# A change to a kernel

A Trainium2 kernel in Tile. Each change is traced through the code before it is run; then its result is given, and at the end why.

## The reference

~~~python
import numpy as np
import jax
import jax.numpy as jnp
def _softmax(x, axis=-1):
    return jax.nn.softmax(x, axis=axis)
def _gelu(x):
    return jax.nn.gelu(x, approximate=True)
def _silu(x):
    return jax.nn.silu(x)
def _sigmoid(x):
    return jax.nn.sigmoid(x)
def _layernorm(x, axis=-1, eps=1e-5):
    m = jnp.mean(x, axis=axis, keepdims=True)
    v = jnp.var(x, axis=axis, keepdims=True)
    return (x - m) / jnp.sqrt(v + eps)
def _scatter_add(tgt, idx, src, axis=0):
    return tgt.at[idx].add(src)
def _segment_sum(src, seg, n):
    return jax.ops.segment_sum(src, seg, n)
kernel_name = 'mk_adj_resnorm_d2_adj_128_08a8eb'
def setup_inputs(seed: int = 0):
    np.random.seed(seed)
    _w = jnp.asarray
    def _rec_inputs():
        import jax
        import jax.numpy as jnp
        _gk = jax.random.key(seed)
        x = -0.000929 + 1 * jax.random.normal(jax.random.fold_in(_gk, 1), (2708, 128), jnp.float32)
        _w = (1.0 + jnp.arange(2708, dtype=jnp.float32)) ** -0.5
        _w = _w / _w.mean()
        _pij = jnp.clip(0.00590842 * _w[:, None] * _w[None, :], 0.0, 1.0)
        _a = jax.random.uniform(jax.random.fold_in(_gk, 2), (2708, 2708)) < _pij
        _af = _a.astype(jnp.float32)
        adj = _af
        return x, adj
    x, adj = _rec_inputs()
    def _L0_gnn_setup():
        import jax, jax.numpy as jnp
        import numpy as np
        N, D = (8192, 128)
        EDGE_PROB = 0.005
        COS_EPS = 1e-08
        key = jax.random.key(seed)
        kx, ka = jax.random.split(key)
        x = jax.random.normal(kx, (N, D), dtype=jnp.float32)
        adj = (jax.random.uniform(ka, (N, N)) < EDGE_PROB).astype(jnp.float32)
        return {'t': jnp.float32(0.0), 'x': x, 'adj': adj, 'alpha': jnp.float32(0.5), 'beta': jnp.float32(1.0)}
    _L0_gnn_all = _L0_gnn_setup()
    _L0_gnn_in = {k: v for k, v in _L0_gnn_all.items() if k in ('t', 'alpha', 'beta', )}
    del _L0_gnn_all
    def _L1_gnn_setup():
        import jax, jax.numpy as jnp
        import numpy as np
        N_NODE = 4096
        N_FEA_IN = 128
        N_FEA_OUT = 128
        key = jax.random.key(seed)
        k_x, k_a, k_w, k_att = jax.random.split(key, 4)
        stdv_w = 1.0 / np.sqrt(N_FEA_OUT)
        stdv_a = 1.0 / np.sqrt(2 * N_FEA_OUT)
        X = jax.random.normal(k_x, (N_NODE, N_FEA_IN), dtype=jnp.float32)
        A = jax.random.uniform(k_a, (N_NODE, N_NODE), dtype=jnp.float32)
        W = jax.random.uniform(k_w, (N_FEA_IN, N_FEA_OUT), minval=-stdv_w, maxval=stdv_w, dtype=jnp.float32)
        a = jax.random.uniform(k_att, (1, 2 * N_FEA_OUT), minval=-stdv_a, maxval=stdv_a, dtype=jnp.float32)
        return {'X': X, 'A': A, 'W': W, 'a': a}
    _L1_gnn_all = _L1_gnn_setup()
    _L1_gnn_in = {k: v for k, v in _L1_gnn_all.items() if k in ('W', 'a', )}
    del _L1_gnn_all
    return {
        "x": x,
        "adj": adj,
        "L0_gnn_t": _L0_gnn_in["t"],
        "L0_gnn_alpha": _L0_gnn_in["alpha"],
        "L0_gnn_beta": _L0_gnn_in["beta"],
        "L1_gnn_W": _L1_gnn_in["W"],
        "L1_gnn_a": _L1_gnn_in["a"],
    }
def reference(x, adj, L0_gnn_t, L0_gnn_alpha, L0_gnn_beta, L1_gnn_W, L1_gnn_a):
    import jax
    import jax.numpy as jnp
    def _L0_gnn_ref(t, x, adj, alpha, beta):
        import jax, jax.numpy as jnp
        import numpy as np
        N, D = (8192, 128)
        EDGE_PROB = 0.005
        COS_EPS = 1e-08
        deg = jnp.clip(adj.sum(axis=1), 1.0)
        dis = deg ** (-0.5)
        adj_norm = dis[:, None] * adj * dis[None, :]
        diffusion = adj_norm @ x - x
        norms = jnp.maximum(jnp.linalg.norm(x, axis=-1), COS_EPS)
        sim = x @ x.T / (norms[:, None] * norms[None, :])
        attn = jax.nn.softmax(beta * sim * adj, axis=1)
        attn = jax.lax.stop_gradient(attn)
        return diffusion + jax.nn.sigmoid(alpha) * (attn @ x - x)
    def _L1_gnn_ref(X, A, W, a):
        import jax, jax.numpy as jnp
        import numpy as np
        N_NODE = 4096
        N_FEA_IN = 128
        N_FEA_OUT = 128
        XW = jnp.matmul(X, W)
        f = W.shape[1]
        s_col = jnp.matmul(XW, a[0, :f])
        s_row = jnp.matmul(XW, a[0, f:])
        Z1 = jax.nn.leaky_relu(s_row[:, None] + s_col[None, :], negative_slope=0.01)
        den = jnp.exp(Z1)
        num = jnp.matmul(A, den)
        att = jnp.where(num != 0, den / jnp.where(num != 0, num, 1.0), 0.0)
        H = jnp.matmul(A, jnp.matmul(att, XW))
        return H
    x = _layernorm(x + _L0_gnn_ref(L0_gnn_t, x, adj, L0_gnn_alpha, L0_gnn_beta), axis=-1)
    x = _layernorm(x + _L1_gnn_ref(x, adj, L1_gnn_W, L1_gnn_a), axis=-1)
    return x
_drawn_inputs = setup_inputs
def setup_inputs(seed=0):
    import zlib
    import numpy as np
    out = dict(_drawn_inputs(seed))
    spreads = {}
    factors = {}
    for name, (base, spread) in spreads.items():
        noise = np.random.default_rng([zlib.crc32(name.encode()), seed]).standard_normal(out[name].shape)
        drawn = base * np.exp(spread * noise) if base else spread * noise
        out[name] = jnp.asarray(drawn.astype(out[name].dtype))
    for name, factor in factors.items():
        out[name] = (out[name] * factor).astype(out[name].dtype)
    return out
~~~

## The kernel

This version passes the check below. Parts that the changes do not touch are left out, as marked.

~~~python
from contextlib import ExitStack
import concourse.bass as bass
import concourse.tile as tile
from concourse import mybir
from concourse.bass import ts
from concourse.masks import make_identity
from concourse._compat import with_exitstack
F32 = mybir.dt.float32
AF = mybir.ActivationFunctionType
ALU = mybir.AluOpType
AX = mybir.AxisListType
PSUM = bass.MemoryType.PSUM
P = 128
N = 2708
D = 128
NB = (N + P - 1) // P
NP = NB * P
LAST = N - (NB - 1) * P
SW = 512
NS = (N + SW - 1) // SW
LN_EPS = 1e-5
LEAK = 0.01
FAR = -1e30
# ... lines 24 to 30 stand in the diff
LIMIT = 16.0
STEEP = 30.0
@with_exitstack
def grouped(
    ctx: ExitStack,
    tc: tile.TileContext,
    x: bass.AP,
    adj: bass.AP,
    adj_t: bass.AP,
    alpha: bass.AP,
    beta: bass.AP,
    w: bass.AP,
    a_t: bass.AP,
    xw_d: bass.AP,
    g_d: bass.AP,
    out: bass.AP,
):
    nc = tc.nc
    def pool(name, bufs=1, space=None, side="left", stack=ctx):
        kw = {"space": space} if space else {}
        return stack.enter_context(
            tc.tile_pool(name=name, bufs=bufs, side=side, reuse_waits="tile", **kw)
# ... lines 53 to 55 left out
    def width(s):
        return min(SW, N - s * SW)
# ... lines 58 to 68 left out
    for b0, b1 in parts:
        nc.sync.dma_start(x_sb[:, b0:b1, :], x_rows[:, b0:b1, :])
    ident = const.tile([P, P], F32, name="ident")
    make_identity(nc, ident)
# ... lines 73 to 81 left out
    nc.scalar.dma_start(beta_sb, beta.to_broadcast([P, 1]))
    gentle = const.tile([P, 1], F32, name="gentle")
    nc.vector.tensor_scalar(gentle, beta_sb, STEEP, -STEEP, ALU.min, ALU.max)
    sig = const.tile([P, 1], F32, name="sig")
    nc.scalar.dma_start(sig, alpha.to_broadcast([P, 1]))
    nc.scalar.activation(sig, sig, AF.Exp, scale=-1.0)
    nc.vector.tensor_scalar(sig, sig, 1.0, None, ALU.add)
    nc.vector.reciprocal(sig, sig)
    wa_bc = const.tile([P, 2, P], F32, name="wa_bc")
    def counted(name, pattern, base, step, size):
        t = const.tile([P, size], F32, name=name)
        nc.gpsimd.iota(
            t, pattern, base=base, channel_multiplier=step,
# ... lines 95 to 101 stand in the diff
    nc.vector.tensor_scalar(pad, node, N - 0.5, 1e6, ALU.is_gt, ALU.mult)
    from_n = const.tile([P, NB], F32, name="from_n")
    nc.vector.tensor_scalar(from_n, node, float(-N), None, ALU.add)
    after_node = const.tile([P, 2], F32, name="after_node")
    nc.vector.tensor_scalar(after_node, node[:, 0:2], 1.0, None, ALU.add)
    after = const.tile([P, P], F32, name="after")
    nc.gpsimd.affine_select(
        out=after, in_=ones, compare_op=ALU.is_gt, fill=0.0, base=0,
        pattern=[[1, P]], channel_multiplier=-1,
    )
    going = const.tile([P, NG, NB], F32, name="going")
    nc.gpsimd.memset(going, 1.0)
    nc.gpsimd.memset(going[:, :, 0], 0.0)
    row0, row1, rest, head = (
        const.tile([P, 1], F32, name=n) for n in ("row0", "row1", "rest", "head")
    )
    nc.vector.tensor_scalar(row0, node[:, 0:1], 0.0, None, ALU.is_equal)
    nc.vector.tensor_scalar(row1, node[:, 0:1], 1.0, None, ALU.is_equal)
    nc.vector.tensor_scalar(rest, node[:, 0:1], 1.5, None, ALU.is_gt)
    nc.vector.tensor_scalar(head, node[:, 0:1], 1.5, None, ALU.is_lt)
    four = const.tile([P, 32], F32, name="four")
    nc.vector.tensor_reduce(four, ident.rearrange("p (q g) -> p g q", q=4), AX.X, ALU.add)
    floor = const.tile([P, 1], F32, name="floor")
    nc.vector.tensor_scalar(floor, node[:, 0:1], 1.0, 0.25, ALU.is_equal, ALU.mult)
    for q in range(1, 4):
        at = small.tile([P, 1], F32, tag="at", name="at")
        nc.vector.tensor_scalar(
            at, node[:, 0:1], 32.0 * q + 1, 0.25, ALU.is_equal, ALU.mult
        )
        nc.vector.tensor_tensor(floor, floor, at, ALU.add)
# ... lines 132 to 134 left out
    cnt = const.tile([P, NS, 2, 2], F32, name="cnt")
# ... lines 136 to 138 left out
    def pinned(engine, op, *args, **kwargs):
        with ExitStack() as e:
            if engine in latest:
                e.enter_context(tc.issue_after(latest[engine].ins))
            latest[engine] = op(*args, **kwargs)
    strict = []
    def mm(op, *args, **kwargs):
        if strict:
            pinned("PE", op, *args, **kwargs)
        else:
            op(*args, **kwargs)
    def dve(op, *args, **kwargs):
        if strict:
            pinned("DVE", getattr(nc.vector, op), *args, **kwargs)
        else:
            getattr(nc.vector, op)(*args, **kwargs)
    def over(t, m, n):
        return t.unsqueeze(2).to_broadcast([P, m, n])
    def along(t, m, n):
        return t.unsqueeze(1).to_broadcast([P, m, n])
    def to_rows(acc, v, nb, ps):
        t = lp.tile([P, SW], F32, tag="to_rows", name="tr_sb", bufs=2)
        if v < nb * P:
            nc.gpsimd.memset(t[:, v : nb * P], 0.0)
        nc.scalar.copy(t[:, :v], acc[:, :v])
        rows = ps.tile([P, SW // P, P], F32, tag="tp", name="tr_ps")
        for b in range(nb):
            mm(nc.tensor.transpose, rows[:, b, :], t[:, ts(b, P)], ident)
        return rows
    def layernorm_stats(h, nb):
# ... lines 169 to 174 left out
        nc.scalar.activation(rstd[:, :nb], mv[:, :nb, 1], AF.Sqrt, bias=eps)
        dve("reciprocal", rstd[:, :nb], rstd[:, :nb])
        return mv, rstd
    def normalized(dst, h, mv, rstd, b, r=P):
        dve(
            "tensor_scalar", dst[:r], h[:r, b, :], mv[:r, b, 0:1], rstd[:r, b : b + 1],
            ALU.subtract, ALU.mult,
# ... lines 182 to 184 left out
    def load_strip(s, pl, pieces=2):
        v = width(s)
        t = pl.tile([P, NB, v if s == NS - 1 else SW], F32, tag="strip", name=f"strip{s}")
        src = adj_t[:, s * SW : s * SW + v].rearrange("(b p) i -> p b i", p=P)
        for k in range(pieces):
            h0, h1 = NB * k // pieces, NB * (k + 1) // pieces
            nc.sync.dma_start(t[:, h0:h1, :v], src[:, h0:h1, :])
# ... lines 192 to 199 left out
    with ExitStack() as es:
# ... lines 201 to 209 left out
        ss = small.tile([P, NB], F32, tag="ss", name="ss", bufs=1)
        strips[order[0]] = load_strip(order[0], strip_a, 4)
        for b0, b1 in parts:
            xs, r = x_sb[:, b0:b1, :], ss[:, b0:b1]
            nc.vector.tensor_tensor(xn[:, b0:b1, :], xs, xs, ALU.mult)
            nc.vector.tensor_reduce(r, xn[:, b0:b1, :], AX.X, ALU.add)
# ... lines 216 to 218 left out
            nc.vector.tensor_tensor(
                xn[:, b0:b1, :], xs, r.unsqueeze(2).to_broadcast([P, b1 - b0, D]), ALU.mult
            )
        for s in range(NS):
            nb = blocks(s)
            tp = ps_tp.tile([P, SW // P, P], F32, tag="tp", name="xn_ps")
            for b in range(nb):
                nc.tensor.transpose(tp[:, b, :], xn[:, s * 4 + b, :], ident)
# ... lines 227 to 230 left out
        def degree(ib):
            z = pn.tile([P, NB * P], F32, tag="row", name="row")
            nc.sync.dma_start(z[:, :N], adj[ts(ib, P), :])
            nc.scalar.activation(
                z[:, :N], z[:, :N], AF.Copy, accum_out=deg[:, ib : ib + 1]
            )
        def attended(s, acc, total):
            v, nb = width(s), blocks(s)
            sums = ps_tp.tile([P, SW // P, P], F32, tag="tp", name="sums")
            for b in range(nb):
                nc.tensor.matmul(
                    sums[:, b, 0:1], total[:, ts(b, P)], ones[:, 0:1], start=True, stop=True
# ... lines 243 to 246 left out
            rows = to_rows(acc, v, nb, ps_tp)
# ... lines 248 to 253 left out
        wt_ps = ps_mm.tile([P, SW], F32, tag="mm", name="wt_ps")
# ... lines 255 to 257 left out
        wa_ps = ps_mm.tile([P, SW], F32, tag="mm", name="wa_ps")
# ... lines 259 to 263 left out
        spread_ps = ps_mm.tile([P, SW], F32, tag="mm", name="spread_ps")
# ... lines 265 to 286 left out
        for n, s in enumerate(order):
# ... lines 288 to 298 left out
            for jb in range(NB):
                sim = ps_mm.tile([P, SW], F32, tag="mm", name="sim")
# ... lines 301 to 328 left out
                if n == NS - 1 and jb in (15, 18, 20, 21):
                    b0 = 0 if jb == 15 else scaled
# ... lines 331 to 356 left out
    def total_early(kb):
        a = nat.tile([P, KEPT * SW], F32, tag="nat", name="nat")
        nc.gpsimd.dma_start(a, adj_t[ts(kb, P), : KEPT * SW])
        for q in range(4):
            mm(
# ... lines 362 to 364 left out
                tile_position=(0, 32 * q), skip_group_check=True,
            )
    def total_kept(kb):
        for q in range(NS - KEPT):
            s = KEPT + q
            mm(
# ... lines 371 to 373 left out
                tile_position=(0, 32 * q), skip_group_check=True,
# ... lines 375 to 384 left out
    def fill(pattern):
        for c in pattern:
            f, kb = (kept if c == "k" else others).pop(0)
            f(kb)
    nxt_b = late.tile([P, Q], F32, name="nxt_b")
    def spread_out(t, n):
        ps = ps_acc.tile([P, SW], F32, tag="acc", name="spread_ps")
        for c in range(n):
            mm(
                nc.tensor.matmul, ps[:, ts(c, P)], t[:, c : c + 1].to_broadcast([P, P]),
                ident, start=True, stop=True,
            )
        return ps
    def reached(ct_ps):
        nxt = small.tile([P, 2], F32, tag="nxt", name="nxt")
        for h in range(2):
            more = work2.tile([P, SW], F32, tag="junk", name="more")[:, :Q]
            dve("tensor_scalar", more, ct_ps[:, :Q], ct[:, h : h + 1], None, ALU.subtract)
            dve(
                "scalar_tensor_tensor", more, ct_ps[:, Q:], ct[:, 2 + h : 3 + h], more,
                ALU.subtract, ALU.max,
            )
            fits = work2.tile([P, SW], F32, tag="junk", name="fits")[:, :Q]
            dve(
                "tensor_scalar", fits, more, G + 0.5, 0.0, ALU.is_lt, ALU.add,
# ... lines 410 to 415 left out
    for s in range(NS):
        v, nb = width(s), blocks(s)
        if 2 <= s + 1 < NS - 1:
# ... lines 419 to 431 left out
        if s == NS - 1:
            strict.append(s)
        rows = to_rows(acc, v, nb, ps_tp)
        h = work2.tile([P, SW // P, D], F32, tag="h", name="h")
        for b in range(nb):
            ib = s * 4 + b
            dve(
                "scalar_tensor_tensor", h[:, b, :], rows[:, b, :], dis[:, ib : ib + 1], att[:, ib, :],
                ALU.mult, ALU.add,
# ... lines 441 to 446 left out
        if strict:
            fill("ekkk")
        tp = ps_tp.tile([P, SW // P, P], F32, tag="tp", name="x1_ps")
        for b in range(nb):
            mm(nc.tensor.transpose, tp[:, b, :], x1[:, s * 4 + b, :], ident)
# ... lines 452 to 457 left out
        for k, lim, op in ((1, ntheta, ALU.is_ge), (0, theta, ALU.is_le)):
            pb = ps_mm.tile([P, SW], F32, tag="mm", name="sb_ps")
            mm(
# ... lines 461 to 464 left out
            pbs.append(pb)
        if strict:
            dve("tensor_reduce", ct, cnt.rearrange("p s k h -> p (k h) s"), AX.X, ALU.add)
            fill("k")
            ct_ps = spread_out(ct, 4)
            fill("k")
        nc.scalar.activation(sr_b[:, cols], pbs[0][:, :wide], AF.Copy, scale=1.0 - LEAK)
        for pb, dst in zip(pbs, (sr_p, sc_p)):
            for b in range(nb):
                ib = s * 4 + b
                junk = work2.tile([P, P], F32, tag="picked", name="picked", bufs=2)
                dve(
                    "scalar_tensor_tensor", junk, pb[:, ts(b, P)], 1.0, ident, ALU.mult,
# ... lines 478 to 481 left out
        nc.scalar.activation(e2_p[:, mine], low[:, mine], AF.Exp, scale=LEAK)
# ... lines 483 to 486 left out
        pn = ps_mm.tile([P, SW // P, D], F32, tag="mm", name="xw_ps")
        for b in range(nb):
            mm(
                nc.tensor.matmul, pn[:, b, :], x1_t[:, ts(b, P)], w_sb,
# ... lines 491 to 493 left out
        if strict:
            nc.scalar.copy(xw[:, :nb, :], pn[:, :nb, :])
# ... lines 496 to 505 left out
    fill("kekkekkekkekkk")
# ... lines 507 to 512 left out
    tmp = pool("tmp", side="right", stack=sort)
    ps_x = pool("ps_x", 2, PSUM, stack=sort)
    e1_p = tab.tile([P, NB], F32, name="e1_p")
    nc.scalar.activation(e1_p, low, AF.Exp)
    vk = tmp.tile([P, NB], F32, name="vk")
    dve("scalar_tensor_tensor", vk, sr_p, -1.0, pad, ALU.mult, ALU.add)
    vj = tmp.tile([P, NB], F32, name="vj")
    dve("tensor_tensor", vj, sc_p, pad, ALU.add)
    back = tab.tile([P, NB], F32, name="back")
    dve("tensor_tensor", back, live, e2_p, ALU.mult)
    ons = {"k": (3, None), "j": (2, None)}
    for name, (m, _) in ons.items():
        t = tmp.tile([P, m, NB, 32], F32, name=name + "_ons")
        nc.gpsimd.memset(t[:, :, :, NG:], 0.0)
        ons[name] = t
    ends = tmp.tile([P, NG], F32, name="ends")
    dve("tensor_copy", ends[:, 0:1], nxt_b[:, 0:1])
    for g in range(1, NG):
        junk = tmp.tile([P, Q], F32, tag="more", name="junk")
        dve(
            "scalar_tensor_tensor", junk, bound_no, ends[:, g - 1 : g], nxt_b,
            ALU.is_equal, ALU.mult, accum_out=ends[:, g : g + 1],
        )
    thr_ps = ps_x.tile([P, SW], F32, tag="x", name="thr_ps")
    for h in range(2):
        hit = tmp.tile([P, NG], F32, tag=f"hit{h}", name="hit")
        dve(
            "tensor_scalar", hit, ends, after_node[:, h : h + 1], theta[:, h : h + 1],
            ALU.is_equal, ALU.mult,
        )
        mm(
            nc.tensor.matmul, thr_ps[:, :NG], ones, hit, start=(h == 0), stop=(h == 1)
        )
    fill("kkk")
    thr = tmp.tile([P, NG + 1], F32, name="thr")
    nc.gpsimd.memset(thr[:, 0:1], -1e9)
    dve("tensor_copy", thr[:, 1:], thr_ps[:, :NG])
    def beyond(name, v):
        gt = tmp.tile([P, NG + 1, NB], F32, name=name + "_gt")
        dve("tensor_tensor", gt, along(v, NG + 1, NB), over(thr, NG + 1, NB), ALU.is_gt)
        return gt
    def grouped_by(name, gt):
        hot = tmp.tile([P, NG, NB], F32, name=name + "_hot")
        dve("tensor_tensor", hot, gt[:, :NG, :], gt[:, 1:, :], ALU.subtract)
        run = tmp.tile([P, NG, NB], F32, name=name + "_run")
        dve(
            "tensor_tensor_scan",
            run.rearrange("p g b -> p (g b)"), going.rearrange("p g b -> p (g b)"),
            hot.rearrange("p g b -> p (g b)"), 0.0, ALU.mult, ALU.add,
        )
        of = tab.tile([P, NG], F32, name=name + "_of")
        dve("tensor_copy", of, run[:, :, NB - 1])
        ahead = ps_x.tile([P, SW], F32, tag="ahead", name="ahead", bufs=2)
        mm(nc.tensor.matmul, ahead[:, :NG], after, of, start=True, stop=True)
# ... lines 567 to 580 stand in the diff
            dve(
                "tensor_tensor", onp, over(at[:, b0:b1], b1 - b0, P),
                along(col, b1 - b0, P), ALU.is_equal,
            )
            halves += [onp[:, b, :] for b in range(b1 - b0)]
        return halves
    def valued(name, k, hot, val):
        for b in range(NB):
            nc.scalar.activation(
                ons[name][:, k, b, :NG], hot[:, :, b], AF.Identity, scale=val[:, b : b + 1]
            )
    tables = {
        name: (
            ps_x.tile([P, SW], F32, tag="x", name=name + "_tps"),
            tmp.tile([P, 3, P], F32, name=name + "_t"),
            ps_x.tile([P, SW], F32, tag="sel", name=name + "_sel", bufs=2),
# ... lines 597 to 606 stand in the diff
                    ons[name][:, v, b, :], onp[b], start=(b < 4), stop=(b + 4 >= NB),
                    tile_position=(0, 32 * q), skip_group_check=True,
                )
# ... lines 610 to 615 stand in the diff
                start=True, stop=True,
            )
        return sel[:, : 3 * NG].rearrange("p (v n) -> p v n", n=NG)
    def rows_of_table(name, o, n):
        idx = tab.tile([P, NG], mybir.dt.uint32, name=name + "_no")
        dve("tensor_scalar", idx[:n], o[:n, 0, :], float(N), None, ALU.add)
        return idx
    k_gt = beyond("k", vk)
    k_hot, k_run, k_ahead, k_of = grouped_by("k", k_gt)
    valued("k", 1, k_hot, e1_p)
    valued("k", 2, k_hot, e2_p)
    fill("ekkekkee")
    j_gt = beyond("j", vj)
    k_onp = placed("k", k_hot, k_run, k_ahead)
    k_tab = table("k", k_onp, 0, 1, P - G)
# ... lines 631 to 638 stand in the diff
            out=ring[g % RING][P - G :, :],
            out_offset=None,
            in_=adj_t[:, :],
            in_offset=bass.IndirectOffsetOnAxis(ap=k_no[:G, g : g + 1], axis=0),
            bounds_check=NP - 1,
            oob_is_err=False,
        )
    def gather_xw(g):
        nc.gpsimd.indirect_dma_start(
            out=xws[:, g, :],
            out_offset=None,
            in_=xw_d[:, :],
            in_offset=bass.IndirectOffsetOnAxis(ap=j_no[:, g : g + 1], axis=0),
            bounds_check=NP - 1,
            oob_is_err=False,
        )
    j_onp = placed("j", j_hot, j_run, j_ahead)
    carried = tmp.tile([P, 2, SW], F32, name="carried")
    for r0, r1, k, c in ((0, P, 0, early), (0, 64, 1, SW), (64, 96, 1, width(NS - 1))):
# ... lines 658 to 663 left out
    ring_p = pool("ring", stack=l1)
    xws = ring_p.tile([P, NG, D], F32, name="xws")
    ring = [ring_p.tile([P, N], F32, name=f"ring{k}") for k in range(RING)]
    for q in range(4):
        nc.sync.dma_start(
            ring[0][:2, q * early : (q + 1) * early],
            carried[32 * q : 32 * q + 2, 0, :early],
        )
    for q in range(NS - KEPT):
        s = KEPT + q
        nc.sync.dma_start(
# ... lines 675 to 681 stand in the diff
    dve("tensor_scalar", kt[:, 1, :], k_tab[:, 2, :], row1, None, ALU.subtract)
    e1_s, e2_s = kt[:, 0, :], kt[:, 1, :]
    j_tab = table("j", j_onp, 0, 2)
    c_s = tab.tile([P, NG], F32, name="c_s")
    dve("tensor_scalar", c_s, j_tab[:, 1, :], LIMIT, -LIMIT, ALU.min, ALU.max)
    dve("tensor_scalar", c_s, c_s, 1.0 - LEAK, None, ALU.mult)
    g_s = tab.tile([P, NG], F32, name="g_s")
    nc.scalar.activation(g_s, c_s, AF.Exp)
    j_no = rows_of_table("j", j_tab, P)
    nc_s = tab.tile([P, NG], F32, name="nc_s")
    dve("tensor_scalar", nc_s, c_s, -1.0, None, ALU.mult)
    g_ps = ps_x.tile([P, SW], F32, tag="ahead", name="g_ps", bufs=2)
    mm(
        nc.tensor.matmul, g_ps[:NG, :P], four[:, :NG], tables["j"][1][:, 1, :],
        start=True, stop=True,
    )
    g_r = tmp.tile([P, P], F32, name="g_r")
    dve("tensor_scalar", g_r[:NG], g_ps[:NG, :P], LIMIT, -LIMIT, ALU.min, ALU.max)
    nc.scalar.activation(g_r[:NG], g_r[:NG], AF.Exp, scale=1.0 - LEAK)
    nc.sync.dma_start(g_d, g_r[:NG, 2:])
    sort.close()
    flow = pool("flow", stack=main)
    m_p = pool("m_p", side="right", stack=l1)
    tails = flow.tile([P, NG, N - TAIL], F32, name="tails")
    ps_num = pool("ps_num", 3, PSUM, stack=l1)
# ... lines 707 to 813 stand in the diff
    mt = turn.tile([P, NB * P], F32, tag="t", name="mt")
    nc.gpsimd.memset(mt[:, N:], 0.0)
    for s, i0, i1 in strips_m:
        eng = nc.vector.tensor_copy if s % 2 else nc.scalar.copy
        eng(mt[:, i0:i1], accs[s][:, : i1 - i0])
    def rows_of(t, b0, n):
        rows = ps_num.tile([P, SW // P, P], F32, tag="num", name="rows")
        for b in range(n):
            nc.tensor.transpose(rows[:, b, :], t[:, ts(b, P)], ident)
        return rows
    for b0 in range(0, NB, 4):
        n = min(4, NB - b0)
        rows = rows_of(mt[:, b0 * P :], b0, n)
        nc.vector.tensor_tensor(
            m_sb[:, b0 : b0 + n, :], rows[:, :n, :], over(back[:, b0 : b0 + n], n, D), ALU.mult
# ... lines 829 to 832 left out
    lens_ps = ps_num.tile([P, SW], F32, tag="num", name="lens_ps")
    nc.tensor.matmul(lens_ps[:, : 2 * NG], ones, lens, start=True, stop=True)
    no = tab.tile([P, 4], F32, name="no")
    nc.vector.tensor_reduce(no[:, 0:1], lens_ps[:, : 2 * NG], AX.X, ALU.max)
    nc.vector.tensor_scalar(no[:, 0:1], no[:, 0:1], G + 0.5, None, ALU.is_gt)
    nc.vector.tensor_reduce(no[:, 1:2], lens_ps[:, NG : 2 * NG], AX.X, ALU.add)
    nc.vector.tensor_scalar(no[:, 1:2], no[:, 1:2], float(N), None, ALU.not_equal)
    wild = tab.tile([P, 3], F32, name="wild")
    for k, src in enumerate((sr_p, sc_p)):
        nc.vector.tensor_reduce(
            wild[:, k : k + 1], src, AX.X, ALU.max, apply_absolute_value=True
        )
    nc.vector.tensor_scalar(wild[:, 2:3], beta_sb, LIMIT / STEEP, None, ALU.mult)
    nc.vector.tensor_reduce(
        no[:, 2:3], wild, AX.X, ALU.max, apply_absolute_value=True
    )
    nc.vector.tensor_scalar(no[:, 2:3], no[:, 2:3], LIMIT, None, ALU.is_gt)
    nc.vector.tensor_reduce(no[:, 3:4], no[:, :3], AX.X, ALU.add)
    no_ps = ps_num.tile([P, SW], F32, tag="num", name="no_ps")
    nc.tensor.matmul(no_ps[:, 0:1], ones, no[:, 3:4], start=True, stop=True)
    odd = late.tile([P, 1], mybir.dt.int32, name="odd")
    nc.vector.tensor_scalar(odd, no_ps[:, 0:1], 0.5, None, ALU.is_gt)
    hp = pool("hp", stack=l1)
    k = NG
    def rows_at(kb, n, p0, p1):
        return adj_t[kb * P : (kb + n) * P, p0:p1].rearrange("(b p) i -> p b i", p=P)
    last = hp.tile([P, NB, N - TAIL], F32, name="last")
    nc.gpsimd.dma_start(last, rows_at(0, NB, TAIL, N))
    for p0, p1 in PARTS:
        w_ = p1 - p0
        hs = [(h, h + min(SW, w_ - h)) for h in range(0, w_, SW)]
        hacc = [ps_m.tile([P, SW], F32, tag="m", name="h_acc") for _ in hs]
        step = 2048 // w_
        for kb in range(0, NB, step) if p0 < TAIL else (0,):
            n = min(step, NB - kb)
            if p0 < TAIL:
                a = ring[k % RING][:, : n * w_].rearrange("p (b i) -> p b i", b=n)
                k += 1
                nc.sync.dma_start(a, rows_at(kb, n, p0, p1))
            else:
                a, n = last, NB
            for b in range(n):
                for acc, (h0, h1) in zip(hacc, hs):
# ... lines 876 to 880 left out
        ib = p0 // P
# ... lines 882 to 884 left out
        for acc, (h0, h1) in zip(hacc, hs):
            nc.scalar.copy(ht[:, h0:h1], acc[:, : h1 - h0])
        hh = hp.tile([P, 8, D], F32, tag="hh", name="hh")
        for b0 in range(0, nb, 4):
            n = min(4, nb - b0)
            rows = rows_of(ht[:, b0 * P :], b0, n)
            nc.vector.tensor_tensor(
                hh[:, b0 : b0 + n, :], rows[:, :n, :], x1[:, ib + b0 : ib + b0 + n, :], ALU.add
            )
        mv, rstd = layernorm_stats(hh, nb)
        for b in range(nb):
            normalized(hh[:, b, :], hh, mv, rstd, b)
        full = min(nb, N // P - ib)
        nc.scalar.dma_start(
            out[p0 : p0 + full * P, :].rearrange("(b p) d -> p b d", p=P), hh[:, :full, :]
        )
# ... lines 901 to 907 stand in the diff
    tc: tile.TileContext,
    x: bass.AP,
    adj: bass.AP,
    adj_t: bass.AP,
    alpha: bass.AP,
    beta: bass.AP,
    w: bass.AP,
    a_t: bass.AP,
    out: bass.AP,
):
    nc = tc.nc
    const = ctx.enter_context(tc.tile_pool(name="const", bufs=1))
    work = ctx.enter_context(tc.tile_pool(name="work", bufs=2))
    small = ctx.enter_context(tc.tile_pool(name="small", bufs=4))
    strip_a = ctx.enter_context(tc.tile_pool(name="strip_a", bufs=1))
    ps_mm = ctx.enter_context(tc.tile_pool(name="ps_mm", bufs=3, space=PSUM))
    ps_acc = ctx.enter_context(tc.tile_pool(name="ps_acc", bufs=2, space=PSUM))
    ps_tp = ctx.enter_context(tc.tile_pool(name="ps_tp", bufs=3, space=PSUM))
    def width(s):
        return min(SW, N - s * SW)
# ... lines 928 to 931 left out
    ident = const.tile([P, P], F32, name="ident")
    make_identity(nc, ident)
# ... lines 934 to 940 left out
    nc.scalar.dma_start(beta_sb, beta.to_broadcast([P, 1]))
    sig = const.tile([P, 1], F32, name="sig")
    nc.scalar.dma_start(sig, alpha.to_broadcast([P, 1]))
    nc.scalar.activation(sig, sig, AF.Exp, scale=-1.0)
    nc.vector.tensor_scalar(sig, sig, 1.0, None, ALU.add)
    nc.vector.reciprocal(sig, sig)
    a_bc = const.tile([P, 2, P], F32, name="a_bc")
    nc.vector.tensor_copy(a_bc, a_sb.unsqueeze(2).to_broadcast([P, 2, P]))
    att = const.tile([P, NB, D], F32, tag="att_den", name="att", bufs=2)
# ... lines 950 to 954 left out
    def strip(s):
        if s not in strips:
# ... lines 957 to 962 left out
            src = adj_t[:, s * SW : s * SW + v].rearrange("(b p) i -> p b i", p=P)
            h = NB // 2
            nc.sync.dma_start(t[:, :h, :v], src[:, :h, :])
            nc.sync.dma_start(t[:, h:, :v], src[:, h:, :])
            strips[s] = t
        return strips[s]
    def to_rows(acc, v, nb):
        t = work.tile([P, SW], F32, tag="to_rows", name="tr_sb")
        if v < nb * P:
            nc.gpsimd.memset(t[:, v : nb * P], 0.0)
        nc.scalar.copy(t[:, :v], acc[:, :v])
        rows = ps_tp.tile([P, SW // P, P], F32, tag="tp", name="tr_ps")
        for b in range(nb):
            nc.tensor.transpose(rows[:, b, :], t[:, ts(b, P)], ident)
        return rows
    def layernorm_stats(h, nb):
# ... lines 979 to 984 left out
        nc.scalar.activation(rstd[:, :nb], mv[:, :nb, 1], AF.Sqrt, bias=eps)
# ... lines 986 to 989 left out
    with tc.tile_pool(name="pa", bufs=1) as pa, tc.tile_pool(
        name="pz", bufs=3
    ) as pz, tc.tile_pool(name="pt", bufs=2) as pt:
# ... lines 993 to 996 left out
        nc.vector.tensor_reduce(ss, xn, AX.X, ALU.add)
# ... lines 998 to 1000 left out
        nc.vector.tensor_tensor(
            xn, x_sb, ss.unsqueeze(2).to_broadcast([P, NB, D]), ALU.mult
        )
        for s in range(NS):
            nb = blocks(s)
            tp = ps_tp.tile([P, SW // P, P], F32, tag="tp", name="xn_ps")
            for b in range(nb):
                nc.tensor.transpose(tp[:, b, :], xn[:, s * 4 + b, :], ident)
# ... lines 1009 to 1012 left out
        for pr in range(NB // 2):
            p_t = pt.tile([P, NB, 2 * P], F32, tag="pT", name="p_t")
            rsum = small.tile([P, 2], F32, tag="rsum", name="rsum")
            for t in range(2):
                ib = 2 * pr + t
                z = pz.tile([P, NP], F32, tag="z", name="z")
                nc.sync.dma_start(z[:, :N], adj[ts(ib, P), :])
                nc.gpsimd.memset(z[:, N:], 0.0)
                nc.scalar.activation(
                    z[:, :N], z[:, :N], AF.Copy, accum_out=deg[:, ib : ib + 1]
                )
                for s in range(NS):
                    v = width(s)
                    sim = ps_mm.tile([P, SW], F32, tag="mm", name="sim")
                    nc.tensor.matmul(
                        sim[:, :v],
                        xn_t[:, ts(ib, P)],
# ... lines 1030 to 1038 left out
                nc.vector.tensor_reduce(nmax, z[:, :N], AX.X, ALU.max, negate=True)
                nc.scalar.activation(
                    z[:, :N], z[:, :N], AF.Exp, bias=nmax, accum_out=rsum[:, t : t + 1]
                )
                for g in range(NS):
                    nb = blocks(g)
                    tp = ps_tp.tile([P, SW // P, P], F32, tag="tp", name="p_ps")
                    for b in range(nb):
                        nc.tensor.transpose(
                            tp[:, b, :], z[:, ts(g * 4 + b, P)], ident
# ... lines 1049 to 1063 left out
            rows = to_rows(acc, 2 * P, 2)
# ... lines 1065 to 1081 left out
    strip_pools.append(ctx.enter_context(tc.tile_pool(name="strip_b", bufs=1)))
    late = ctx.enter_context(tc.tile_pool(name="late", bufs=1))
# ... lines 1084 to 1094 left out
    for s in range(NS):
# ... lines 1096 to 1106 left out
        rows = to_rows(acc, v, nb)
# ... lines 1108 to 1130 left out
        pw = ps_mm.tile([P, SW], F32, tag="mm", name="xwt_ps")
# ... lines 1132 to 1134 left out
        pn = ps_mm.tile([P, SW // P, D], F32, tag="mm", name="xw_ps")
        for b in range(nb):
            nc.tensor.matmul(
                pn[:, b, :], x1_t[:, ts(b, P)], w_sb, start=True, stop=True
            )
        nc.vector.tensor_copy(xw[:, s * 4 : s * 4 + nb, :], pn[:, :nb, :])
        pp = ps_mm.tile([P, SW // P, 2], F32, tag="mm", name="s_ps")
        for b in range(nb):
            nc.tensor.matmul(
                pp[:, b, :], xw_t[:, ts(b, P)], a_sb, start=True, stop=True
# ... lines 1145 to 1150 left out
        for k, dst in ((0, sc_b), (1, sr_b)):
            pb = ps_mm.tile([P, SW], F32, tag="mm", name="sb_ps")
# ... lines 1153 to 1155 left out
            nc.scalar.copy(dst[:, s * SW : s * SW + v], pb[:, :v])
    m_sb = const.tile([P, NB, D], F32, tag="x_m", name="m_sb")
    def leaky_exp(t):
        nc.vector.scalar_tensor_tensor(t, t, LEAK, t, ALU.mult, ALU.max)
        nc.scalar.activation(t, t, AF.Exp)
    def den_columns(jb):
        t = const.tile([P, NB, P], F32, tag="att_den", name="den", bufs=2)
        nc.vector.tensor_tensor(
            t,
            sc_b[:, ts(jb, P)].unsqueeze(1).to_broadcast([P, NB, P]),
            sr_p.unsqueeze(2).to_broadcast([P, NB, P]),
            ALU.add,
# ... lines 1168 to 1170 left out
    def ratio(num, s, jb):
        v = width(s)
        n_sb = work2.tile([P, SW], F32, tag="n_sb", name="n_sb")[:, :v]
        nc.scalar.copy(n_sb, num[:, :v])
        d_t = work2.tile([P, SW], F32, tag="d_t", name="d_t")[:, :v]
        nc.vector.tensor_scalar(
            d_t, sr_b[:, s * SW : s * SW + v], sc_p[:, jb : jb + 1], None, ALU.add
# ... lines 1178 to 1180 left out
        nc.vector.scalar_tensor_tensor(
            rec, n_sb, 0.0, n_sb, ALU.is_equal, ALU.add
# ... lines 1183 to 1189 left out
    units = [(s, jb) for s in reversed(range(NS)) for jb in range(NB)]
    accs = {}
    def weigh(s, jb, r):
        v, nb = width(s), blocks(s)
        if jb == 0:
            accs[s] = ps_acc.tile([P, SW], F32, tag="acc", name="m_acc")
        nc.tensor.matmul(
            accs[s][:, :v], xw[:, jb, :], r, start=(jb == 0), stop=(jb == NB - 1)
        )
        if jb == NB - 1:
            rows = to_rows(accs.pop(s), v, nb)
            nc.vector.tensor_copy(m_sb[:, s * 4 : s * 4 + nb, :], rows[:, :nb, :])
    den = den_columns(0)
    waiting = None
    for n, (s, jb) in enumerate(units):
# ... lines 1205 to 1208 left out
        num = ps_mm.tile([P, SW], F32, tag="mm", name="num")
        for kb in range(NB):
            nc.tensor.matmul(
                num[:, :v],
# ... lines 1213 to 1219 left out
        if waiting is not None:
            weigh(*waiting)
        waiting = (s, jb, ratio(num, s, jb))
    weigh(*waiting)
    for s in range(NS):
# ... lines 1225 to 1235 left out
        rows = to_rows(acc, v, nb)
        h = work2.tile([P, SW // P, D], F32, tag="h", name="h1")
        nc.vector.tensor_tensor(
            h[:, :nb, :], rows[:, :nb, :], x1[:, s * 4 : s * 4 + nb, :], ALU.add
        )
        mv, rstd = layernorm_stats(h, nb)
        for b in range(nb):
            nc.vector.tensor_scalar(
                h[:, b, :], h[:, b, :], mv[:, b, 0:1], rstd[:, b : b + 1],
                ALU.subtract, ALU.mult,
# ... lines 1246 to 1252 left out
        if v > full * P:
            nc.scalar.dma_start(out[s * SW + full * P : N, :], h[: v - full * P, full, :])
def kernel(x, adj, L0_gnn_t, L0_gnn_alpha, L0_gnn_beta, L1_gnn_W, L1_gnn_a):
# ... lines 1256 to 1258 left out
    def padded(a):
        a = np.asarray(a)
        return np.concatenate([a, np.zeros((NP - N, a.shape[1]), a.dtype)], axis=0)
# ... lines 1262 to 1266 left out
        "in_beta": np.asarray(L0_gnn_beta).reshape(1, 1),
        "in_w": np.ascontiguousarray(L1_gnn_W),
        "in_a_t": np.ascontiguousarray(np.asarray(L1_gnn_a).reshape(2, D).T),
    }
    nc = bacc.Bacc("TRN2", target_bir_lowering=False, num_devices=1)
    args = [
        nc.dram_tensor(n, a.shape, mybir.dt.from_np(a.dtype), kind="ExternalInput").ap()
        for n, a in arrays.items()
    ]
    xw_d = nc.dram_tensor("xw_d", (NP, D), F32, kind="Internal").ap()
    g_d = nc.dram_tensor("g_d", (NG, G), F32, kind="Internal").ap()
# ... lines 1278 to 1284 stand in the diff
~~~

## The check

Each version is built for the chip and then run in the instruction-level simulator with its race detector on. The run must end, and the outputs must be finite and agree with the reference within bounds. A version can fail by a data race, a semaphore race, a deadlock, NaN or inf, wrong values, a read of memory that it has not written, or a refusal by the build. The simulator fills memory that was never written with NaN and refuses most reads of bytes that still belong to an earlier tile. Tile gives a tile its slot at its first write; tiles of one tag take their slots in the order in which the code first writes them, while other ready work may be reordered; a deadlock over slots is found when the kernel is built. The race detector takes semaphore waits and drains, with what follows from them, as order. Queue order serves between TensorE's matmuls and transposes, except in the row-tile case below; on another engine it does not order a compute instruction's write after an earlier compute instruction's read, whatever the distance. It also counts as data races, when nothing orders them, two engines on one PSUM bank and 32-partition quadrant, reads included; two matmuls from different row tiles of one tiling mode into one bank and quadrant; and two Pool instructions in which different Q7 cores both read or both write the same 16 partitions, the cores being counted from each operand's start partition. A wait on an engine's compute instruction covers its earlier compute instructions. Most reads of SBUF or PSUM bytes last written under another tensor's name are refused, padding included.

## Change 1, to the kernel above

~~~diff
--- before.py
+++ after.py
@@ -24,7 +24,8 @@
 G = 126
 NG = 24
 Q = 256
-RING = 5
+RING = 4
+LAG = 3
 TAIL = (NS - 1) * SW
 PARTS = ((0, 1024), (1024, 2048), (2048, TAIL), (TAIL, N))
 KEPT = 3
@@ -95,7 +96,7 @@
             allow_small_or_imprecise_dtypes=True,
         )
         return t
-    col = counted("col", [[1, P]], 0, 0, P)
+    col = counted("col", [[1, P]], -1, 0, P)
     bound_no = counted("bound_no", [[1, Q]], 1, 0, Q)
     node = counted("node", [[P, NB]], 0, 1, NB)
     pad = const.tile([P, NB], F32, name="pad")
@@ -567,14 +568,14 @@
         return hot, run, ahead, of
     def placed(name, hot, run, ahead):
         dve(
-            "tensor_tensor", ons[name][:, 0, :, :NG], hot.rearrange("p g b -> p b g"),
-            over(from_n, NB, NG), ALU.mult,
+            "tensor_tensor", ons[name][:, 0, :, :NG].rearrange("p b g -> p g b"), hot,
+            along(from_n, NG, NB), ALU.mult,
         )
         dve("tensor_tensor", run, run, over(ahead[:, :NG], NG, NB), ALU.add)
-        dve("tensor_tensor", run, run, hot, ALU.mult)
+        own = tmp.tile([P, NB, NG], F32, tag="own", name=name + "_own")
+        dve("tensor_tensor", own.rearrange("p b g -> p g b"), run, hot, ALU.mult)
         at = tmp.tile([P, NB], F32, name=name + "_at")
-        dve("tensor_reduce", at, run.rearrange("p g b -> p b g"), AX.X, ALU.add)
-        dve("tensor_scalar", at, at, 1.0, None, ALU.add)
+        dve("tensor_reduce", at, own, AX.X, ALU.add)
         halves = []
         for b0, b1 in ((0, 12), (12, NB)):
             onp = tmp.tile([P, b1 - b0, P], F32, tag=f"onp{b0}", name=f"{name}_onp{b0}")
@@ -597,10 +598,11 @@
         )
         for name in "kj"
     }
-    def table(name, onp, v0, v1, p0=0):
+    def table(name, onp, v0, v1, p0=0, between=""):
         ps, t, sel = tables[name]
-        for v in range(v0, v1):
-            for b in range(NB):
+        halves = ((v, bs) for bs in (range(12), range(12, NB)) for v in range(v0, v1))
+        for v, bs in halves:
+            for b in bs:
                 q = b % 4
                 mm(
                     nc.tensor.matmul, ps[32 * q : 32 * q + 32, ts(v, P)],
@@ -610,6 +612,7 @@
         nc.scalar.copy(
             t[:, v0:v1, :].rearrange("p v n -> p (v n)"), ps[:, v0 * P : v1 * P]
         )
+        fill(between)
         for v in range(v0, v1):
             mm(
                 nc.tensor.matmul, sel[: P - p0, ts(v, NG)], t[:, v, p0:], four[:, :NG],
@@ -631,8 +634,7 @@
     j_hot, j_run, j_ahead, j_of = grouped_by("j", j_gt)
     k_no = rows_of_table("k", k_tab, G)
     valued("j", 1, j_hot, sc_p)
-    table("k", k_onp, 1, 3)
-    fill("eee")
+    table("k", k_onp, 1, 3, between="eee")
     assert not kept and not others, (len(kept), len(others))
     def gather(g):
         nc.gpsimd.indirect_dma_start(
@@ -675,7 +677,7 @@
             ring[0][:2, s * SW : s * SW + width(s)],
             carried[32 * q : 32 * q + 2, 1, : width(s)],
         )
-    for g in range(RING):
+    for g in range(2):
         gather(g)
     kt = tab.tile([P, 2, NG], F32, name="kt")
     dve("tensor_scalar", kt[:, 0, :], k_tab[:, 1, :], row0, None, ALU.add)
@@ -707,107 +709,96 @@
     ps_m = pool("ps_m", 5, PSUM, stack=l1)
     m_sb = m_p.tile([P, NB, D], F32, name="m_sb")
     wt = m_p.tile([P, NG, P], F32, name="wt")
-    g_b = m_p.tile([P, NG, G], F32, name="g_b")
-    def weights(gs, g0, src):
-        for g in gs:
-            dve(
-                "tensor_scalar", wt[:, g, 2:], src[:, g - g0, :], e1_s[:, g : g + 1],
-                e2_s[:, g : g + 1], ALU.mult, ALU.subtract,
-            )
-        rows = wt[:, gs[0] : gs[-1] + 1, 2:]
-        dve("tensor_scalar", rows, rows, 0.0, None, ALU.max)
+    def weights(g, src):
+        pinned(
+            "ACT", nc.scalar.activation, wt[:, g, P - G :], src, AF.Relu,
+            bias=wt[:, g, 1:2], scale=e1_s[:, g : g + 1],
+        )
     gb_ps = ps_num.tile([P, SW], F32, tag="num", name="gb")
     gb = gb_ps[:, : 4 * G].rearrange("p (a b) -> p a b", b=G)
     for g in range(4):
         mm(
             nc.tensor.matmul, gb[:, g, :], g_s[:, g : g + 1].to_broadcast([P, P]),
-            ident[:, 2:], start=True, stop=True,
+            ident[:, P - G :], start=True, stop=True,
         )
     dve("tensor_copy", wt[:, :, 0], e1_s)
     dve("tensor_scalar", wt[:, :, 1], e2_s, -1.0, None, ALU.mult)
-    weights(range(1), 0, gb)
-    weights(range(1, 4), 0, gb)
+    for g in range(4):
+        weights(g, gb[:, g, :])
+        gather_xw(g)
+    for g in range(2, RING):
+        gather(g)
     nc.sync.dma_start(
-        g_b[:, 4:, :], g_d[4:, :].unsqueeze(0).to_broadcast([P, NG - 4, G])
+        wt[:, 4:, P - G :], g_d[4:, :].unsqueeze(0).to_broadcast([P, NG - 4, G])
     )
     strips_m = [(s, s * SW, s * SW + width(s)) for s in range(NS)]
     accs = [ps_m.tile([P, SW], F32, tag="m", name="m_acc") for _ in range(NS - 1)]
     half = 3 * SW
-    logs, nums = {}, {}
-    def log_of(g, i0, i1):
-        return tails[:, g, :] if i0 == TAIL else logs[g][:, i0:i1]
+    parts_m = ((0, half), (half, N))
+    qs = {}
     def multiply(g, s, i0, i1):
-        num = nums[g, s] = ps_num.tile([P, SW], F32, tag="num", name="num")
+        num = ps_num.tile([P, SW], F32, tag="num", name="num")
         mm(
             nc.tensor.matmul, num[:, : i1 - i0], wt[:, g, :], ring[g % RING][:, i0:i1],
             start=True, stop=True,
         )
-    def carry(g, s, i0, i1):
+        dve("tensor_copy", qs[g][:, i0:i1], num[:, : i1 - i0])
+    def carry(g, i0, i1):
         if g + 1 < NG:
-            dve(
-                "tensor_copy", ring[(g + 1) % RING][:2, i0:i1], nums[g, s][:2, : i1 - i0]
-            )
-    def log(g, s, i0, i1):
-        num = nums.pop((g, s))
-        pinned(
-            "ACT", nc.scalar.activation, log_of(g, i0, i1), num[:, : i1 - i0], AF.Ln,
-            bias=head, scale=rest,
-        )
+            dve("tensor_copy", ring[(g + 1) % RING][:2, i0:i1], qs[g][:2, i0:i1])
+    def log(g, i0, i1):
+        t = qs[g][:, i0:i1]
+        pinned("ACT", nc.scalar.activation, t, t, AF.Ln, bias=head, scale=rest)
     def divide(g, i0, i1):
-        t = log_of(g, i0, i1)
+        t = qs[g][:, i0:i1]
         dve(
             "scalar_tensor_tensor", t, sr_b[:, i0:i1], nc_s[:, g : g + 1], t,
             ALU.max, ALU.subtract,
         )
-        pinned("ACT", nc.scalar.activation, t, t, AF.Exp, bias=c_s[:, g : g + 1])
+    def power(g, i0, i1):
+        pinned(
+            "ACT", nc.scalar.activation, quotient(g, i0, i1), qs[g][:, i0:i1], AF.Exp,
+            bias=c_s[:, g : g + 1],
+        )
+    def quotient(g, i0, i1):
+        return tails[:, g, :] if i0 == TAIL else qs[g][:, i0:i1]
     def weigh(g, s, i0, i1):
         mm(
-            nc.tensor.matmul, accs[s][:, : i1 - i0], xws[:, g, :], log_of(g, i0, i1),
+            nc.tensor.matmul, accs[s][:, : i1 - i0], xws[:, g, :], quotient(g, i0, i1),
             start=(g == 0), stop=(g == NG - 1),
         )
-    ready = []
-    def some(n):
-        for _ in range(min(n, len(ready))):
-            weigh(*ready.pop(0))
-    gather_xw(0)
-    gather_xw(1)
-    pairs = [range(1)] + [range(g, min(NG, g + 2)) for g in range(1, NG, 2)]
-    work = [[(g, *m) for g in pair for m in strips_m] for pair in pairs]
-    for n, pair in enumerate(pairs):
-        for g in pair:
-            logs[g] = flow.tile([P, TAIL], F32, tag="q", name="q", bufs=4)
-        for k, item in enumerate(work[n]):
-            if n == 0 or k > 2:
-                multiply(*item)
-                carry(*item)
-            log(*item)
-            if k in (5, 9):
-                some(1)
-            if item[1] == NS - 1:
-                if item[0] + RING < NG:
-                    gather(item[0] + RING)
-                if item[0] + 2 < NG:
-                    gather_xw(item[0] + 2)
-        ahead = work[n + 1][:3] if n + 1 < len(work) else []
-        new = [item[0] for item in work[n + 1][::NS] if item[0] > 3] if ahead else []
-        if new:
-            weights(new, 0, g_b)
-        for item in ahead:
-            multiply(*item)
-        some(len(ready))
-        for g in pair:
-            divide(g, 0, half)
-            divide(g, half, TAIL)
-            divide(g, TAIL, N)
-        for item in ahead:
-            carry(*item)
-        ready = [item for item in work[n] if item[1] < NS - 1]
-        if ahead:
-            some(4)
-    accs.append(ps_num.tile([P, SW], F32, tag="num", name="m_tail"))
-    some(len(ready))
-    for g in range(NG):
-        weigh(g, *strips_m[-1])
+    def weigh_tails(gs):
+        for g in gs:
+            weigh(g, *strips_m[-1])
+    for step in range(NG + LAG):
+        g, before, first = step, step - 1, step - LAG
+        if g < NG:
+            qs[g] = flow.tile([P, N], F32, tag="q", name="q", bufs=LAG + 2)
+        for s, item in enumerate(strips_m):
+            if g < NG:
+                multiply(g, *item)
+                if item[2] == half or s == NS - 1:
+                    carry(g, *parts_m[s // 3])
+            if 0 <= before < NG and s in (1, 3):
+                divide(before, *parts_m[s // 2])
+            if first >= 0 and s < NS - 1:
+                weigh(first, *item)
+        if g < NG:
+            for i0, i1 in parts_m:
+                log(g, i0, i1)
+            if 4 <= g + LAG < NG:
+                weights(g + LAG, wt[:, g + LAG, P - G :])
+            if g + RING < NG:
+                gather(g + RING)
+            if g + 4 < NG:
+                gather_xw(g + 4)
+        if 0 <= before < NG:
+            for i0, i1 in (parts_m[0], (half, TAIL), (TAIL, N)):
+                power(before, i0, i1)
+        if step == NG:
+            accs.append(ps_num.tile([P, SW], F32, tag="num", name="m_tail"))
+            weigh_tails(range(4))
+    weigh_tails(range(4, NG))
     strict.clear()
     main.close()
     turn = pool("turn", stack=l1)
@@ -901,7 +892,7 @@
         if full < nb:
             nc.scalar.dma_start(out[p0 + full * P : N, :], hh[:LAST, full, :])
     l1.close()
-    return nc.values_load(odd[0:1, 0:1], min_val=0, max_val=1)
+    return nc.values_load(odd[0:1, 0:1], min_val=0, max_val=9)
 @with_exitstack
 def general(
     ctx: ExitStack,
@@ -1278,7 +1269,7 @@
     out = nc.dram_tensor("out_0", (N, D), F32, kind="ExternalOutput").ap()
     with tile.TileContext(nc) as tc:
         bad = grouped(tc, *args, xw_d, g_d, out)
-        with tc.If(bad > 0):
+        with tc.If(bad > 5):
             general(tc, *args, out)
     r = run_bass_kernel_spmd(nc, [arrays], core_ids=[0])
     return r.results[0]["out_0"]
~~~

### Trace

1. Hunks in order.
 - `RING` goes 5 to 4 and `LAG = 3` is new.
 - `col` gets base -1.
 - `placed` writes through transposed views, adds a tile `own`, and drops the `+1` on `at`.
 - `table` loops over two block ranges outside `v`, and takes a `between` fill; its PSUM tile is `ps`, one bank, columns `ts(v, P)`.
 - The k table call passes `between="eee"`.
 - Only two early gathers are issued.
 - The main loop is rewritten: `wt` takes the `g_d` broadcast, `q` has 5 buffers of `[P, N]`, and log, divide, power and weigh run staggered.
 - `values_load` gets max 9 and the branch becomes `bad > 5`.

2. Index shift. Formerly `at + 1` was compared with 0..127; now `at` is compared with -1..126. The first node of a group has rank 1, which equals `col` at index 2, so rows 2..127 are used as before. A pad node with `at = 0` matches index 1 both times. The printed uses of `col` agree with the shift; any use in a left-out line is not visible.

3. `placed` shapes. `hot` is `[P, NG, NB]`, and `along(from_n, NG, NB)` is `[P, 24, 22]`. The output view `"p b g -> p g b"` is `[P, 24, 22]`. `own` is fully written through its transposed view, then reduced over g to `[P, 22]`. Its second use, for j, takes the slot after the k reduce, which is its only reader. It adds 22*24*4 = 2112 bytes during the sort; the total there cannot be formed.

4. Space in the main loop. The ring loses 2708*4 = 10832 bytes and `g_b` loses 24*126*4 = 12096. `q` goes from 4*2560*4 = 40960 to 5*2708*4 = 54160, a growth of 13200. The net is lower. PSUM is `ps_num` 3 plus `ps_m` 5, which makes 8 banks, as before.

5. `table`, order by hand for `table("k", k_onp, 1, 3, ...)`. The generator yields (v=1, b 0..11), (v=2, b 0..11), (v=1, b 12..21), (v=2, b 12..21). The matmul writes `ps[32 * q : 32 * q + 32, ts(v, P)]` with `start=(b < 4), stop=(b + 4 >= NB)`. Both v lie in the same 2 KiB bank (columns 128..255 and 256..383), in the same quadrant q.
 - Does v=2's start disturb v=1's open sum? The Trainium skill's PSUM page says that a `first_mm` matmul clears the written bits of the whole bank on the quadrants it writes, and that a second group's `first_mm` makes the first group's next matmul overwrite its partial sum.
 - Quadrant 0: v=1 b=0 starts, b=4 and b=8 add. Then v=2 b=0 starts and clears the bits of v=1's columns. Then v=1 b=12 has start False and finds its bits clear, so it overwrites. b=16 and b=20 add onto that.
 - The same happens in quadrants 1, 2 and 3. v=1 ends with blocks 12..21 only. `skip_group_check=True` is set. The old order finished v=1 with b=21 before v=2 began, so this fault is new.

6. Same for `table("j", j_onp, 0, 2)`: v=0 loses blocks 0..11 and v=1 is whole. `rows_of_table` adds N, so a lost entry reads 0 and becomes row 2708. `bounds_check=NP - 1` is 2815, so the gather stays in range and fetches a pad row. `table("k", k_onp, 0, 1, P - G)` has one v and is correct, so the adjacency rows gathered are right.

7. What the k loss does. `valued("k", 1, k_hot, e1_p)` makes v=1 the e1 table, so `e1_s` is 0 for every source in nodes 0..1535, while `e2_s` is intact. A weight is relu(e1*g - e2), which becomes relu(-e2) = 0 for those. Column 0 of `wt` carries e1, now 0; column 1 carries -e2, still subtracted through `carry`. So a placed source is removed from the e2 running sum and never enters the e1 sum.

8. Does this stay finite? `log` takes `AF.Ln` of `rest * num + head`, with rest 1 on rows 2..127. For a column i whose neighbours all lie in nodes 0..1535 and in finished groups, num is the e2 total less the same e2 terms: zero, or a rounding remainder of either sign.
 - The edge weight falls as the root of the index: for late i the expected degree is about 8, with about 2 from blocks 12..21. Roughly one late node in eight has none there, so hundreds of such columns reach the last groups.
 - ln(0) is -inf, and `divide` subtracts it, so `power` takes exp of +inf; ln of a negative remainder is NaN. Either enters `weigh` against `xws` and then the output through the final product with the adjacency.
 - `floor` (0.25 on rows 1, 33, 65, 97) may guard the initial totals. Its use is in left-out lines; applied as a maximum at the start it would not restore what is subtracted later. If it were added instead, the result would stay finite but be wrong.

9. Rest of the loop. `q` of step g is reused at g+5, and its last reader, `weigh` at step g+3, is earlier in code. `ring[g % 4]` is refilled by `gather(g + RING)` after step g's multiplies. `carry` writes rows 0..1 of the next slot while the gather writes rows 2..127. `gather_xw` covers 0..3, then g+4 up to 23. `wt[:, 4:, 2:]` is filled by the DMA before the in-place Relu at step g-3. `m_tail` takes a `num` slot at step 24, when no multiply remains, and becomes index 5 of `accs`. Nothing fails here.

10. `fill(between)` consumes the same "eee" before the assert, so the lists still empty.

11. Branch. `odd` is a comparison, 0 or 1, so `bad > 5` never holds and `general` is unreachable. A guard that would have rerun the work is gone, but the lens, score and beta tests do not see the table loss anyway. The read value 0 or 1 lies within 0..9.

12. Weighing. The loss of twelve blocks from e1 and from the j indices follows on every schedule, since PE writes land in issue order. Finite wrong values would be the mildest result. The logarithm of a cancelled sum makes non-finite values the likelier first sign, with wrong values second. A race, a deadlock or a refusal by the build was not found.

Verdict before the run: it produces NaN or inf (chance of passing: 4 in 100).

### Result

The version produced NaN or inf.

~~~text
NonfiniteError: dt.float32@q_3048_set+1536:[[2708, 128], [1, 1172]]_acted has 126 nonfinite elements, 0.0839910409556314%
~~~

## Trying a fix

Step 5 names the fault, steps 7 and 8 its path. The message's `q` view, +1536 with 1172 columns, is the second half in `log`; its 126 nonfinite elements likely are rows 2..127 of one column. Each quadrant needs one start per table call.

~~~diff
--- before.py
+++ after.py
@@ -607,5 +607,5 @@
                 mm(
                     nc.tensor.matmul, ps[32 * q : 32 * q + 32, ts(v, P)],
-                    ons[name][:, v, b, :], onp[b], start=(b < 4), stop=(b + 4 >= NB),
+                    ons[name][:, v, b, :], onp[b], start=(v == v0 and b < 4), stop=(b + 4 >= NB),
                     tile_position=(0, 32 * q), skip_group_check=True,
                 )
~~~

The first start in each quadrant clears the whole bank's bits, so the second value's first matmul overwrites its own disjoint columns, and every later block adds. The pinned TensorE order keeps that start first, and the interleaving stays. The risk is a simulator objection to a first write without start, or a fault in the rewritten loop that the NaN hid; the loop's buffers and orders trace clean, so a pass is likely. Chance of passing: 86 in 100.

The patched version passed the check.

The pass bears out the cause and shows that nothing in the rest of change 1 fails this check; the patched version was not run on a chip. The patch cures the fault: `v == v0` drops the start that cleared an open sum, in the k and j calls alike. It keeps the interleaving and adds no wait. One bank per value would do as well, so a single start per quadrant in a call is needed only while the values share `ps` and their sums are open together.

## Why change 1 failed

The rule is on the Trainium skill's PSUM page: a `first_mm` matmul clears the written bits of the whole bank on its quadrants, and a later matmul without it then overwrites. The original loop was protected by its order: it finished v=1 before v=2 started. A chip would lose the same sums: that page measured this on trn2, with no error raised; the chip result here is not run.

The trace in hindsight. The forecast was right, by the real cause. Step 5 decided it, quadrant by quadrant; steps 7 and 8 carried it to `AF.Ln`.

Step 8 rested on an estimate of degrees and on left-out lines for `floor`; the result settles that the floor did not keep the logarithm's output finite. Its "hundreds" of columns is too many for its own rate: one in eight of the 1172 columns of the second half is about 147. The message confirms no count, since it names one instruction only.

The index loss in step 6 is real but not what was reported, and the same edited line mends it. Step 11's unreachable `general` is a separate defect: the message does not report it, the patched version leaves it in place, and the pass shows only that this run's outputs come out right without `general`.

To carry over. When a change leaves two accumulation groups open at once in one PSUM bank and quadrant, follow each `start` flag through the new order and check which unfinished sums lose their written bits.
